# A change to a kernel

A Trainium2 kernel in raw Bass. Each change is traced through the code before it is run; then its result is given, and at the end why.

## The inputs

The reference program's inputs, by name, type and shape:

~~~text
x: float32 [6250, 256]
src: int32 [106250]
dst: int32 [106250]
edge_attr_128: float32 [106250, 128]
edge_weight1: float32 [106250, 1]
node_vec1: float32 [6250, 1]
node_vec1_n2: float32 [6250, 1]
L0_gnn_W1: float32 [256, 512]
L0_gnn_b1: float32 [512]
L0_gnn_g1: float32 [512]
L0_gnn_bt1: float32 [512]
L0_gnn_W2: float32 [512, 256]
L0_gnn_b2: float32 [256]
L0_gnn_g2: float32 [256]
L0_gnn_bt2: float32 [256]
L0_gnn_eps_gin: float32 []
L1_gnn_Wq: float32 [256, 256]
L1_gnn_bq: float32 [256]
L1_gnn_Wk: float32 [256, 256]
L1_gnn_bk: float32 [256]
L1_gnn_Wv: float32 [256, 256]
L1_gnn_bv: float32 [256]
L1_gnn_Wo: float32 [256, 256]
L1_gnn_bo: float32 [256]
L2_gnn_z_in: float32 [512, 256]
L2_gnn_z_out: float32 [512, 256]
L2_gnn_W_cent: float32 [1, 256]
L2_gnn_b_cent: float32 [256]
L2_gnn_W_vor: float32 [1, 256]
L2_gnn_b_vor: float32 [256]
L2_gnn_W_sum: float32 [128, 256]
L2_gnn_b_sum: float32 [256]
L3_gnn_W_in: float32 [256, 256]
L3_gnn_b_in: float32 [256]
L3_gnn_W_out: float32 [256, 256]
L3_gnn_b_out: float32 [256]
L3_gnn_W_ih: float32 [768, 512]
L3_gnn_b_ih: float32 [768]
L3_gnn_W_hh: float32 [768, 256]
L3_gnn_b_hh: float32 [768]
~~~

## The kernel

This version passes the check below. Parts that the changes do not touch are left out, as marked.

~~~python
import numpy as np
import concourse.bass as bass
from concourse import mybir
from contextlib import ExitStack
F32 = mybir.dt.float32
BF16 = mybir.dt.bfloat16
I32 = mybir.dt.int32
ALU = mybir.AluOpType
ACT = mybir.ActivationFunctionType
AX = mybir.AxisListType
P = 128
N, D, E, EA = 6250, 256, 106250, 128
HID = 2 * D
HEADS, HD = 8, 32
SCALE = 1.0 / float(np.sqrt(HD))
EPS = 1e-5
NW = -(-N // P)
NPAD = NW * P
TAIL = N - (NW - 1) * P
NC = -(-E // P) + 1
U = 16
IT = -(-(NC - 1 + NW - 1) // U)
STEPS = IT * U
ROWS = -(-STEPS // P) * P
RT = ROWS // P
HALF = U // 2
QUAD = 4
BEHIND = 8
AW = D + HEADS
GROUPS = P // HEADS
# ... lines 31 to 36 left out
BANKS = 4
BANK = 512
# ... lines 39 to 42 left out
OCT = 8
OCTS = NC // OCT
BIN_OCTS = STEPS // OCT
EW = EA + 1
ER = EA + 2
HALF_MLP = 12
# ... lines 49 to 55 stand in the diff
assert NC % OCT == 0 and STEPS % OCT == 0 and OCTS % 2 == 0
assert NC % U == 0 and NODE_BITS % U == U - 1
assert STEPS % GROUPS == 0 and STEPS >= NC - 1 + NW - 1 + 0
class Kit:
    pass
def sbuf(nc, ctx, name, shape, dt=F32):
    return ctx.enter_context(nc.sbuf_tensor(name, shape, dt))
class Arena:
    def __init__(self, region):
        self.region, self.at = region, 0
    def take(self, shape, dt=F32):
        words = int(np.prod(shape[1:])) * (2 if dt == BF16 else 4)
        words = -(-words // 4)
        part = self.region[0:shape[0], self.at:self.at + words]
        self.at += words
        assert self.at <= self.region.shape[1], (self.at, self.region.shape)
        if dt != F32:
            part = part.bitcast(dt)
        if len(shape) == 3:
            part = part.rearrange("p (a b) -> p a b", a=shape[1])
        if len(shape) == 4:
            part = part.rearrange("p (a b c) -> p a b c", a=shape[1], b=shape[2])
        return part
def psum(nc, ctx, name, shape, dt=F32):
    return ctx.enter_context(nc.psum_tensor(name, shape, dt))
def sems(nc, k, *names):
    new = [nc.alloc_semaphore(n) for n in names]
    k.stage_sems += new
    return new
# ... lines 85 to 102 left out
def relay_chunk(nc, sp, lasts, row, c, s_row, row0, s_here, s_sum, s_used):
    sp.wait_ge(s_row[c % U], row0 + 16 * (c // U + 1))
    sp.sem_inc(s_here, 1)
# ... lines 106 to 108 left out
def relay_used(nc, sp, lasts, row, c, s_sum, s_used):
# ... lines 110 to 112 left out
    sp.sem_inc(s_used, 1)
# ... lines 114 to 125 left out
def push(pe, k, spare):
    ones = k.ones.bitcast(BF16)
    pe.matmul(spare, ones[:, 0:1], ones[:, 0:1], start=True, stop=True)
def take_banks(act, k, ends, sums, width, place, s_sum, s_taken, s_free, turn=0):
    for w in range(NW):
        at = (w + 1 + turn) % BANKS * BANK
# ... lines 132 to 141 left out
        room = Arena(k.big[:, :])
# ... lines 143 to 290 left out
    hot = room.take([P, 2, OCT, NW], BF16)
    above = room.take([P, P], BF16)
    ones = room.take([P, 2], BF16)
# ... lines 294 to 297 left out
    room = k.binning
# ... lines 299 to 311 left out
    s_fill, s_filled, s_key, s_hot, s_counted, s_line, s_start, s_wins, s_spread, s_taken, s_row, s_wide = sems(
        nc, k, *(f"bp_{n}" for n in ("fill", "filled", "key", "hot", "counted", "line", "start", "wins", "spread",
                                     "taken", "row", "wide")))
    COUNT_AT, LINE_AT, PLACE_AT = 4, 424, 452
    work = Kit()
# ... lines 317 to 353 left out
        def step(s):
            if COUNT_AT + 2 <= s < COUNT_AT + 2 + 4 * OCTS and s % 4 == 2:
                count_bins((s - COUNT_AT - 2) // 4)
            if s == LINE_AT + 8:
                first_chunks()
            if s == LINE_AT + 16:
                windows()
            if PLACE_AT + 2 <= s < PLACE_AT + 2 + 4 * OCTS and s % 4 == 2:
                rank((s - PLACE_AT - 2) // 4)
# ... lines 363 to 426 left out
        def step(s):
            if COUNT_AT <= s < COUNT_AT + 4 * OCTS and s % 4 == 0:
                mark(0, (s - COUNT_AT) // 4)
            if s - LINE_AT in lines:
                lines[s - LINE_AT]()
            if PLACE_AT <= s < PLACE_AT + 4 * OCTS and s % 4 == 0:
                mark(1, (s - PLACE_AT) // 4)
                widen((s - PLACE_AT) // 4)
            if PLACE_AT + 5 <= s < PLACE_AT + 5 + 4 * OCTS and s % 4 == 1:
                place((s - PLACE_AT - 5) // 4)
# ... lines 437 to 439 left out
        at = k.place
        part = bin_i
# ... lines 442 to 450 left out
    work.fill, work.filled, work.tensor, work.vector, work.finish = fill_oct, filled, tensor, vector, finish
# ... lines 452 to 455 left out
        room = Arena(k.side)
# ... lines 457 to 462 left out
        s_zero, s_hot, s_sum, s_taken, s_free, s_here, s_used = sems(nc, k, *(f"l0_{n}" for n in (
            "zero", "hot", "sum", "taken", "free", "here", "used")))
        s_row, row0 = k.s_row, k.rows_before
        k.rows_before += NC
        work = bin_positions(nc, k, ctx, room)
# ... lines 468 to 510 left out
            def hot(s):
                if s >= HALF:
                    dve.wait_ge(s_sum, s + QUAD - HALF + 1)
                compare(dve, k, onehot[:, s % HALF:s % HALF + QUAD, :], None, k.dst[:, s:s + QUAD]).then_inc(s_hot, QUAD)
# ... lines 515 to 524 left out
def node_window(w):
    return bass.ds(w * D, D)
def sum_window(w, width=D):
    return bass.ds(w * AW, width)
def over_windows(engine, *stages, slots=2):
    lead = -(-(slots + max(lag for _, lag in stages)) // PLACES) * PLACES
    def place(n):
        for function, lag in stages:
            if 0 <= n - lag < NW:
                function(n - lag, (n - lag) % slots, TAIL if n - lag == NW - 1 else P)
    for n in range(lead):
        place(n)
    for turn in range(0, (NW - 1 - lead) // PLACES):
        for part in range(PLACES):
            for function, lag in stages:
                function(turn * PLACES + (lead + part - lag), (part - lag) % slots, P)
    for n in range(NW - 1, NW + max(lag for _, lag in stages)):
        place(n)
def early(w, n):
    return isinstance(w, int) and w < n
# ... lines 545 to 553 left out
        moments = fixed.take([P, 4, 2])
# ... lines 555 to 558 left out
        room = Arena(fixed.region[:, fixed.at:])
# ... lines 560 to 563 left out
        stats = room.take([P, 4, NW * 6])
        lines = room.take([P, 4, D])
        nodes_in = room.take([P, 2, NW])
        gates = room.take([P, 4, D])
        both = room.take([P, 2, D])
        zps = [psum(nc, ctx, f"gin_z{i}", [P, 512]) for i in range(2)]
        tps = [psum(nc, ctx, f"gin_t{i}", [P, 512]) for i in range(2)]
# ... lines 571 to 575 left out
        s_w, s_eps, s_z, s_zps, s_zt, s_t, s_stat, s_kept, s_norm1, s_root = sems(
            nc, k, *(f"gina_{n}" for n in ("w", "eps", "z", "zps", "zt", "t", "stat", "kept", "norm1", "root")))
        s_w2, s_act1, s_x, s_u, s_usum, s_usq, s_tot, s_row, s_bc, s_all, s_tick = sems(
            nc, k, *(f"ginb_{n}" for n in ("w", "act1", "x", "u", "usum", "usq", "tot", "row", "bc", "all", "tick")))
        s_line, s_gate, s_both, s_lines, s_cols = sems(nc, k, *(f"ng_{n}" for n in ("line", "gate", "both", "lines", "cols")))
# ... lines 581 to 605 left out
                def add_gates(w, slot, nodes):
                    pool.wait_ge(s_gate, w + 1)
                    if not early(w, 2):
                        pool.wait_ge(s_sent[slot], (w - slot) * 8)
                    pool.tensor_tensor(both[:, slot, :], gates[:, slot * 2, :], gates[:, slot * 2 + 1, :],
                                       ALU.add).then_inc(s_both, 1)
# ... lines 612 to 626 left out
                def measure(w, slot, nodes):
                    dve.wait_ge(s_kept, 2 * w + 2)
                    for m in range(4):
                        here = halves(w)[m // 2][:, m % 2 * P:m % 2 * P + nodes]
                        ins = dve.bn_stats(stats[:, m, bass.ds(w * 6, 6)], here)
                    ins.then_inc(s_stat, 1)
# ... lines 633 to 659 left out
                def turn(w, slot, nodes):
                    pe.wait_ge(s_z, w + 1)
                    if not early(w, 2):
                        pe.wait_ge(s_zt, w - 1)
                    for c in range(2):
                        ins = pe.transpose(zps[slot][:, c * P:(c + 1) * P], z[:, slot, c * P:(c + 1) * P], k.ident[:, :])
                    ins.then_inc(s_zps, 1)
# ... lines 667 to 683 left out
                def copy_turned(w, slot, nodes):
                    act.wait_ge(s_zps, w + 1)
                    if not early(w, 2):
                        act.wait_ge(s_t, w - 1)
                    act.copy(zt[:, slot, :], zps[slot][:, 0:D]).then_inc(s_zt, 1)
# ... lines 689 to 695 left out
        room = Arena(fixed.region[:, fixed.at:])
# ... lines 697 to 701 left out
        part = room.take([P, 2, D])
# ... lines 703 to 796 left out
        room = Arena(k.sims[:, 2 * D:])
# ... lines 798 to 801 left out
        turned = room.take([P, 2, D])
        kv = room.take([P, 2, 2 * D])
        part = room.take([P, 2, D])
        stats = room.take([P, 2 * 9])
# ... lines 806 to 809 left out
        s_w, s_part, s_res, s_mom, s_root, s_inv, s_new, s_kept, s_zps, s_zt, s_qkv, s_kv, s_tick = sems(
            nc, k, *(f"qkv_{n}" for n in ("w", "part", "res", "mom", "root", "inv", "new", "kept", "zps", "zt", "qkv",
                                          "kv", "tick")))
        s_out = sems(nc, k, "qkv_out0", "qkv_out1")
# ... lines 814 to 839 left out
            def measure(w, slot, nodes):
                dve.wait_ge(s_res, w * 2 + 1)
                row_moments(dve, k, part[:, slot, :], stats[:, slot * 9:slot * 9 + 9], s_res, w * 2 + 1).then_inc(s_mom, 1)
# ... lines 843 to 877 left out
            def turn(w, slot, nodes):
                pe.wait_ge(s_new, w + 3)
                pe.wait_ge(s_zt, w + 1)
                for c in range(2):
                    ins = pe.transpose(zps[slot][:, c * P:(c + 1) * P], new[:, slot, c * P:(c + 1) * P], k.ident[:, :])
                ins.then_inc(s_zps, 1)
            def project(w, slot, nodes):
                pe.wait_ge(s_zt, w + 3)
                if isinstance(w, int) and w < 2:
                    pass
                else:
                    pe.wait_ge(s_kv, w - 1)
                for c in range(2):
                    pe.matmul(qps[slot][:, 0:D], turned[:, slot, c * P:(c + 1) * P], wq[:, c, :], start=(c == 0),
                              stop=(c == 1))
                for c in range(2):
                    ins = pe.matmul(kps[slot][:, :], turned[:, slot, c * P:(c + 1) * P], wkv[:, c, :], start=(c == 0),
                                    stop=(c == 1))
                ins.then_inc(s_qkv, 1)
# ... lines 897 to 912 left out
def edge_scores(nc, k):
    with ExitStack() as ctx:
        room = Arena(k.acc)
# ... lines 916 to 986 left out
        def _(dve):
            def hot(q):
                dve.wait_ge(s_wide, q + 1)
                if q >= 2:
                    dve.wait_ge(s_q, 4 + (q - 1) * QUAD)
                at = q * QUAD % HALF
                dve.tensor_scalar(onehot[:, at:at + QUAD, :].rearrange("p s e -> p (s e)"), pps[q % 2][:, :],
                                  k.iota_col[:, 0:1], None, ALU.is_equal).then_inc(s_hot, QUAD)
# ... lines 995 to 999 left out
            def heads(it, u):
                dve.wait_ge(s_prod, it * U + (U + u + 1))
                at = (it * U + u) * HEADS
# ... lines 1003 to 1016 left out
def load_oct(engine, k, g):
    if g >= 2:
        engine.wait_ge(k.s_spread[g % 2], 16 * OCT * (g // 2))
    engine.dma_start(k.staging[:, g % 2, :, :].rearrange("p r d -> p (r d)"),
                     k.edge_rows[:, g * OCT * ER:(g + 1) * OCT * ER]).then_inc(k.s_staged[g % 2], 16)
# ... lines 1022 to 1028 left out
        pool.indirect_dma_start(k.bin_rows, bass.IndirectOffsetOnAxis(ap=k.place[:, c:c + 1], axis=0),
                                k.staging[:, g % 2, j, :], None).then_inc(k.s_spread[g % 2], 16)
def softmax_weights(nc, k):
    T = 5
    STEPS_OF_SCAN = (9, 17)
    with ExitStack() as ctx:
        room = Arena(k.big[:, :])
# ... lines 1036 to 1047 left out
        tps = [psum(nc, ctx, f"sm_t{i}", [P, P]) for i in range(T)]
        rps = psum(nc, ctx, "sm_r", [1, 2, P])
        cps = psum(nc, ctx, "sm_c", [P, 2])
        s_key, s_mask, s_stage, s_turn, s_in, s_c, s_edge, s_row, s_col, s_back, s_bturn, s_out = sems(
# ... lines 1052 to 1087 left out
        def _(pe):
            pe.sem_inc(s_turn, T)
            def turn(base):
                for it in range(0, GS // T):
                    for u in range(T):
                        pe.wait_ge(s_stage, it * T + (base + T + u + 1))
                        pe.wait_ge(s_in if base == 0 else s_out, it * T + (u + 1))
                        pe.transpose(tps[u][:, :], stage[:, u, :], k.ident[:, :]).then_inc(s_turn, 1)
            def edges(n):
# ... lines 1097 to 1100 left out
                pe.matmul(cps[:, n:n + 1], row_in[:, :], k.ones[0:1, 0:1], start=True, stop=True).then_inc(s_row, 1)
# ... lines 1102 to 1106 left out
        def _(dve):
# ... lines 1108 to 1113 left out
            dve.tensor_scalar(neg[:, :], neg[:, :], -BIG, None, ALU.mult).then_inc(s_mask, 1)
# ... lines 1115 to 1118 left out
            dve.sem_inc(s_in, T)
            for it in range(0, GS // T):
                for u in range(T):
                    dve.wait_ge(s_turn, it * T + (T + u + 1))
                    dve.tensor_scalar(three[:, bass.ds(it * T * P + u * P, P)], tps[u][:, :], 1.0, None,
                                      ALU.mult).then_inc(s_in, 1)
            done = [0]
            c = lambda: dve.wait_ge(s_c, done[0])
            def next_c(ins):
                ins.then_inc(s_c, 1)
                done[0] += 1
            def scan(n, out, near, data, tail):
# ... lines 1131 to 1140 left out
                first = 0 if n == 0 else GROUPS - 1
                next_c(dve.memset(by_head(row_open)[:, :, first:first + 1], LOW))
# ... lines 1143 to 1161 left out
            assert done[0] == STEPS_OF_SCAN[0], done
            scan(1, three, drop[:, 1:SCAN + 1], one, slice(0, 1))
            assert done[0] == STEPS_OF_SCAN[1], done
            dve.sem_inc(s_out, T)
            for it in range(0, GS // T):
                for u in range(T):
                    here = sims[:, bass.ds(it * T + u, 1), :, :].rearrange("p j g h -> p (j g) h")
# ... lines 1169 to 1177 stand in the diff
        zeros = room.take([1, BANK])
        sums = psum(nc, ctx, "ws_sums", [P, BANKS * BANK])
# ... lines 1180 to 1188 stand in the diff
                    sp.wait_ge(s_weight, s + QUAD - U)
                sp.dma_start(ring[:, u:u + QUAD, :], k.v_edge[s * P:(s + QUAD) * P, :].rearrange(
                    "(s p) d -> p s d", p=P)).then_inc(s_v[u // QUAD], 16)
# ... lines 1192 to 1201 stand in the diff
                spread_oct(pool, k, g)
            for n in range(2):
                pool.wait_ge(k.s_spread[n], 16 * OCT * OCTS // 2)
        @block.tensor
        def _(pe):
            pe.wait_ge(s_zeros, 1)
            clear_banks(pe, k, sums, zeros, s_sum, s_free)
            for s in range(STEPS):
# ... lines 1210 to 1212 left out
                    pe.wait_ge(s_weight, s + QUAD)
                    pe.wait_ge(s_hot, s + QUAD)
                    pe.wait_ge(s_side, s + QUAD)
# ... lines 1216 to 1221 stand in the diff
                if s >= HALF:
                    dve.wait_ge(s_sum, s + QUAD - HALF + 1)
                compare(dve, k, onehot[:, s % HALF:s % HALF + QUAD, :], None, k.dst[:, s:s + QUAD]).then_inc(s_hot, QUAD)
                dve.tensor_scalar(weighted[:, s % HALF:s % HALF + QUAD, D:], k.sims[:, s * HEADS:(s + QUAD) * HEADS].rearrange(
                    "p (s h) -> p s h", h=HEADS), 1.0, None, ALU.mult).then_inc(s_side, QUAD)
            def weigh(s):
# ... lines 1228 to 1231 left out
                weight = k.sims[:, s * HEADS:(s + QUAD) * HEADS].rearrange("p (s h) -> p s h", h=HEADS)
                dve.tensor_tensor(weighted[:, s % HALF:s % HALF + QUAD, 0:D].rearrange("p s (h d) -> p s h d", h=HEADS),
                                  ring[:, u:u + QUAD, :].rearrange("p s (h d) -> p s h d", h=HEADS),
                                  weight.unsqueeze(3).to_broadcast([P, QUAD, HEADS, HD]), ALU.mult).then_inc(s_weight, QUAD)
            dve.memset(zeros[:, :], 0.0).then_inc(s_zeros, 1)
# ... lines 1237 to 1363 stand in the diff
            for s in range(STEPS):
                q, r = s // OCT, s % OCT
                if s % U == 0:
                    node = load_steps(nc, pe, k.bin_win, s // U)
                if r == 0:
                    pe.wait_ge(s_in[q % RING], 16 * (q // RING + 1))
                if s % QUAD == 0:
                    pe.wait_ge(s_hot, s + QUAD)
# ... lines 1372 to 1380 stand in the diff
                dve.tensor_copy(source[:, q % 2, :], ring[:, q % RING, :, 0].bitcast(I32)).then_inc(s_src, 1)
                dve.tensor_copy(k.idx2[:, steps], ring[:, q % RING, :, 1].bitcast(I32)).then_inc(s_src, 1)
                dve.wait_ge(s_src, 2 * q + 1)
                dve.tensor_tensor(k.rel2[:, steps], source[:, q % 2, :], k.bin_base[:, steps], ALU.subtract).then_inc(s_rel, 1)
            def hot(s):
                dve.wait_ge(s_rel, s // OCT + 1)
                if s >= U:
                    dve.wait_ge(s_sum, s + QUAD - U + 1)
# ... lines 1389 to 1404 stand in the diff
        room = Arena(k.sims)
# ... lines 1406 to 1412 stand in the diff
        moments2 = room.take([P, S, 2])
        scale2 = room.take([P, S])
        shift2 = room.take([P, S])
        sets = Arena(k.side[:, NW * EW:NW * D - 4 * NW])
        attr = k.attr_acc.rearrange("p w d -> p (w d)")
        z = sets.take([P, S, D])
        b_sum = sets.take([P, D])
        part = sets.take([P, S, D])
        sps = [psum(nc, ctx, f"ac_s{i}", [P, 512]) for i in range(2)]
        pps = [psum(nc, ctx, f"ac_p{i}", [P, 512]) for i in range(2)]
        x = k.X.rearrange("p w d -> p (w d)")
        s_w, s_first, s_root1, s_two, s_stats, s_mom2, s_root2, s_inv2, s_shift2, s_new, s_sent = sems(
            nc, k, *(f"ac_{n}" for n in ("w", "first", "root1", "two", "stats", "mom2", "root2", "inv2", "shift2", "new",
# ... lines 1426 to 1432 stand in the diff
        @block.sync
# ... lines 1434 to 1447 stand in the diff
            def fetch(w, slot, nodes):
                pool.wait_ge(s_index, 1)
                if not early(w, S):
                    pool.wait_ge(s_proj, w - (S - 1))
                pool.indirect_dma_start(z[:, slot, :], None, a["L2_gnn_z_out"], bass.IndirectOffsetOnAxis(
# ... lines 1453 to 1463 stand in the diff
            pe.wait_ge(s_w, 16 * 2)
            def turn_banks(w, slot, nodes):
                if not early(w, 2):
                    pe.wait_ge(s_bturned, w - 1)
# ... lines 1468 to 1474 stand in the diff
                pe.matmul(out, sum_t[:, slot, :], w_sum[:, :], start=True, stop=False)
                pe.matmul(out, k.ident[:, :], z[:, slot, :], start=False, stop=True).then_inc(s_proj, 1)
            over(pe, (turn_banks, 0), (project_sums, 2))
        @block.scalar
        def _(act):
            act.wait_ge(s_first, 1)
            act.activation(scale1[:, :], k.moments1[:, :, 1], ACT.Sqrt, bias=quarter[:, 0:1], scale=0.25).then_inc(s_root1, 1)
            act.wait_ge(s_first, 3)
            def twice(w, slot, nodes):
                if not early(w, S):
                    act.wait_ge(s_new, w - (S - 1))
                act.activation(part[:, slot, :], x[:, node_window(w)], ACT.Identity, bias=shift1[:, w:w + 1],
                               scale=scale1[:, w:w + 1]).then_inc(s_two, 1)
            def copy_turned(w, slot, nodes):
                act.wait_ge(s_bturn, w + 1)
                if not early(w, S):
                    act.wait_ge(s_proj, w - (S - 1))
                act.copy(sum_t[:, slot, :], sps[slot % 2][:, 0:P]).then_inc(s_bturned, 1)
# ... lines 1493 to 1496 left out
            def close(w, slot, nodes):
                act.wait_ge(s_shift2, w + 1)
                act.activation(x[:, node_window(w)], part[:, slot, :], ACT.Identity, bias=shift2[:, slot:slot + 1],
                               scale=scale2[:, slot:slot + 1]).then_inc(s_new, 1)
            over(act, (close, 4), (copy_turned, 0), (second_root, 3), (twice, 0))
        @block.vector
        def _(dve):
            dve.tensor_scalar(quarter[:, :], k.eps[:, :], 0.25, None, ALU.mult).then_inc(s_first, 1)
            dve.tensor_copy(k.count_out[:, :], k.attr_acc[:, :, EA]).then_inc(s_count, 1)
            dve.wait_ge(s_count, 1)
            dve.tensor_scalar(k.degrees[:, 1, :], k.count_out[:, :], float(DEGMAX), None, ALU.min).then_inc(s_index, 1)
            dve.wait_ge(s_root1, 1)
            dve.reciprocal(scale1[:, :], scale1[:, :]).then_inc(s_first, 1)
            dve.wait_ge(s_first, 2)
            dve.scalar_tensor_tensor(out=shift1[:, :], in0=k.moments1[:, :, 0], scalar=-1.0, in1=scale1[:, :], op0=ALU.mult,
# ... lines 1512 to 1520 stand in the diff
                dve.wait_ge(s_proj, w + 1)
                dve.tensor_tensor(here, here, pps[slot % 2][:, 0:D], ALU.add).then_inc(s_term, 1)
            def measure(w, slot, nodes):
                dve.wait_ge(s_term, w + 1)
                dve.sem_inc(k.s_hold, 1)
                dve.bn_stats(stats[:, slot, :], part[:, slot, :]).then_inc(s_stats, 1)
            def second_moments(w, slot, nodes):
                dve.wait_ge(s_stats, w + 1)
                if not early(w, S):
                    dve.wait_ge(s_new, w - (S - 1))
                dve.sem_inc(k.s_hold, 1)
                dve.bn_aggr(moments2[:, slot, :], stats[:, slot, :]).then_inc(s_mom2, 1)
            def second_inverse(w, slot, nodes):
                dve.wait_ge(s_root2, w + 1)
                dve.reciprocal(scale2[:, slot:slot + 1], scale2[:, slot:slot + 1]).then_inc(s_inv2, 1)
            def second_shift(w, slot, nodes):
                dve.wait_ge(s_inv2, w + 1)
                dve.scalar_tensor_tensor(out=shift2[:, slot:slot + 1], in0=moments2[:, slot, 0:1], scalar=-1.0,
                                         in1=scale2[:, slot:slot + 1], op0=ALU.mult, op1=ALU.mult).then_inc(s_shift2, 1)
            over(dve, (count, 0), (second_inverse, 4), (add_terms, 3), (second_shift, 4), (measure, 3),
# ... lines 1541 to 1543 left out
def gate_weights(k):
    w = Kit()
    room = Arena(k.sims)
# ... lines 1547 to 1549 left out
    w.share = room.take([P, 2, NW])
    w.met = room.take([P, 2, NW])
    return w
def fold_weights(nc, k, a, gps):
    w = k.gate
    room = Arena(k.X.rearrange("p w d -> p (w d)"))
# ... lines 1556 to 1559 left out
    s_w, s_wide, s_mm, s_read, s_share = sems(nc, k, "fw_w", "fw_wide", "fw_mm", "fw_read", "fw_share")
    jobs = [(way, part) for way in range(2) for part in range(3)]
    work = Kit()
    def sync(sp):
        sp.dma_start(w_ih[:, :, :], a["w_ih_t"].rearrange("(c p) m -> p c m", p=P)).then_inc(s_w, 16)
        for n, name in enumerate(("in", "out")):
            sp.dma_start(w_dir[:, 2 * n:2 * n + 2, :],
                         a[f"L3_gnn_W_{name}"].rearrange("(c p) m -> p c m", p=P)).then_inc(s_w, 16)
            sp.dma_start(b_dir[:, 2 * n:2 * n + 2], a[f"L3_gnn_b_{name}"].rearrange("(c p) o -> p (c o)", p=P),
                         allow_slow_non_contiguous=True).then_inc(s_w, 16)
        sp.dma_start(w.hidden[:, :, :], a["w_hh_t"].rearrange("(c p) m -> p c m", p=P)).then_inc(s_w, 16)
    def tensor(pe):
        def step(t):
# ... lines 1573 to 1575 left out
            way, part = jobs[n]
            h, c = part_of // 2, part_of % 2
            lo, hi = ((0, 2 * D), (2 * D, H3))[h]
            if n == 0 and part_of == 0:
                pe.wait_ge(s_w, 16 * 6)
# ... lines 1581 to 1584 left out
            ins = pe.matmul(gps[h][:, 0:hi - lo], left, w_ih[:, way * 2 + c, lo:hi], start=(c == 0), stop=(c == 1))
            if c == 1:
                ins.then_inc(s_mm, 1)
        return step
    def vector(dve):
        def step(t):
# ... lines 1591 to 1603 left out
            if 0 <= n < len(jobs) and part_of in (3, 5):
                way, part = jobs[n]
# ... lines 1606 to 1611 left out
    work.sync, work.tensor, work.vector = sync, tensor, vector
    work.s_share = s_share
    return work
def gate_parts(nc, k, ctx, room):
# ... lines 1616 to 1618 left out
    turned = room.take([P, 4 * P])
    gates = room.take([P, 4 * D])
    bias = room.take([P, 4 * D])
    bias_hh = room.take([P, 2 * D])
    tps = psum(nc, ctx, "gp_t", [P, 512])
    gps = [psum(nc, ctx, f"gp_g{i}", [P, 512]) for i in range(2)]
    s_b, s_bias, s_rows, s_turn, s_turned, s_mm, s_gate, s_out = sems(
        nc, k, *(f"gp_{n}" for n in ("b", "bias", "rows", "turn", "turned", "mm", "gate", "out")))
    s_state = sems(nc, k, "gp_state0", "gp_state1")
    work = Kit()
# ... lines 1629 to 1643 left out
    def vector(dve, s_taken, s_share):
# ... lines 1645 to 1652 left out
        def step(it, u):
# ... lines 1654 to 1679 left out
    def tensor(pe):
        def step(it, u):
            if u == 4:
# ... lines 1683 to 1686 left out
                for n in range(4):
                    left = rows if n < 2 else state[:, it % 2, :]
                    ins = pe.transpose(tps[:, n * P:(n + 1) * P], left[:, n % 2 * P:(n % 2 + 1) * P], k.ident[:, :])
                ins.then_inc(s_turn, 1)
            if 6 <= u < 14:
# ... lines 1692 to 1698 left out
                if bank == 0:
                    ins = pe.matmul(gps[0][:, :], left, right[:, 0:2 * D], start=(c == 0), stop=(c == 3))
                else:
                    at = 0 if c < 2 else D
# ... lines 1703 to 1706 left out
    work.load_bias, work.sync, work.vector, work.tensor, work.gps = load_bias, sync, vector, tensor, gps
# ... lines 1708 to 1710 left out
        room = Arena(k.side)
# ... lines 1712 to 1718 left out
        s_zeros, s_hot, s_sum, s_taken, s_free, s_lasts, s_here, s_used = sems(nc, k, *(f"l3_{n}" for n in (
            "zeros", "hot", "sum", "taken", "free", "lasts", "here", "used")))
# ... lines 1721 to 1723 left out
        work = gate_parts(nc, k, ctx, room)
# ... lines 1725 to 1784 left out
            def hot(t):
                node = (k.dst if t < STEPS else k.rel2)[:, t % STEPS:t % STEPS + QUAD]
                if t >= HALF:
                    dve.wait_ge(s_sum, t + QUAD - HALF + 1)
                compare(dve, k, onehot[:, t % HALF:t % HALF + QUAD, :], None, node).then_inc(s_hot, QUAD)
# ... lines 1790 to 1800 left out
def gru_close(nc, k, a):
    w = k.gate
    S = 4
    GROUP = 4
    with ExitStack() as ctx:
        room = Arena(k.side)
# ... lines 1807 to 1809 left out
        gates = room.take([P, S, 4 * D])
        part = room.take([P, S, D])
        stats = room.take([P, S * 6])
        moments_now = room.take([P, S * 2])
        moments = room.take([P, NW, 2])
        root = room.take([P, NW])
        tps = [psum(nc, ctx, f"gr_t{i}", [P, 512]) for i in range(2)]
# ... lines 1817 to 1819 left out
        s_mean, s_turn, s_turned, s_mm, s_gate, s_cand, s_tanh, s_new, s_mom, s_kept, s_root, s_inv, s_done, \
            s_out, s_both, s_reset, s_mixed, s_full = sems(nc, k, *(f"gr_{n}" for n in (
# ... lines 1822 to 1825 left out
        over = lambda engine, *stages: over_windows(engine, *stages, slots=S)
        turns = lambda w_, slot: (w_ - slot) * (32 // S)
        @block.sync
        def _(sp):
            def load(w_, slot, nodes):
                if not early(w_, S):
                    sp.wait_ge(s_mom, w_ - (S - 1))
                sp.dma_start(gates[:, slot, :],
                             k.gate_rows[bass.ds(w_ * P, P), :]).then_inc(s_in[slot], 16)
                sp.dma_start(old[:, slot, :], k.x3_rows[bass.ds(w_ * P, P), :]).then_inc(s_in[slot], 16)
# ... lines 1836 to 1844 left out
        def _(pe):
            def turn(w_, slot, nodes):
                pe.wait_ge(s_mean, w_ + 1)
                if not early(w_, 2):
                    pe.wait_ge(s_turned, w_ - 1)
                for c in range(2):
                    ins = pe.transpose(tps[slot % 2][:, c * P:(c + 1) * P], mean[:, slot, c * P:(c + 1) * P], k.ident[:, :])
                ins.then_inc(s_turn, 1)
            def products(w_, slot, nodes):
                pe.wait_ge(s_turned, w_ + 1)
                for lo, hi, used in ((0, 2 * D, s_both), (2 * D, H3, s_cand)):
# ... lines 1856 to 1858 left out
                    for c in range(2):
                        ins = pe.matmul(out, mean_t[:, slot, c * P:(c + 1) * P], w.ways[:, 2 + c, lo:hi], start=(c == 0),
# ... lines 1861 to 1864 left out
        def _(act):
# ... lines 1866 to 1871 left out
            def copy_turned(w_, slot, nodes):
                act.wait_ge(s_turn, w_ + 1)
                if not early(w_, S):
                    act.wait_ge(s_mm, w_ * 2 - (2 * S - 2))
                act.copy(mean_t[:, slot, :], tps[slot % 2][:, 0:D]).then_inc(s_turned, 1)
# ... lines 1877 to 1886 left out
        def _(pool):
# ... lines 1888 to 1891 left out
            def mix(w_, slot, nodes):
                here = part[:, slot, :]
# ... lines 1894 to 1899 left out
        def _(dve):
# ... lines 1901 to 1933 left out
            for n in range(NW):
                dve.tensor_scalar(x[:, n * D:(n + 1) * D], x[:, n * D:(n + 1) * D], moments[:, n, 0:1], root[:, n:n + 1],
                                  ALU.subtract, ALU.mult).then_inc(s_done, 1)
def build(nc, k, a):
    with ExitStack() as ctx:
        k.ctx = ctx
# ... lines 1940 to 1945 left out
        k.node_gates = dram("node_gates", [NPAD, D]).ap()
# ... lines 1947 to 1952 left out
        k.X = k.xs[:, :, :]
        k.big = sbuf(nc, ctx, "big", [P, NW * AW + NW * D])
        k.acc = k.big[:, 0:NW * AW]
        k.side = k.big[:, NW * AW:NW * AW + NW * D]
        k.sims = sbuf(nc, ctx, "sims", [P, STEPS * HEADS])[:, :]
        k.dst = sbuf(nc, ctx, "dst_tab", [P, ROWS])
        k.count_in = sbuf(nc, ctx, "count_in", [P, NW])
        k.count_out = sbuf(nc, ctx, "count_out", [P, NW])
# ... lines 1961 to 1969 left out
        k.binning = Arena(k.sims)
# ... lines 1971 to 1973 left out
        k.attr_acc = k.side[:, 0:NW * EW].rearrange("p (w d) -> p w d", d=EW)
        k.moments1 = k.side[:, NW * D - 2 * NW:].rearrange("p (w m) -> p w m", m=2)
        k.degrees = k.side[:, NW * D - 4 * NW:NW * D - 2 * NW].bitcast(I32).rearrange("p (n w) -> p n w", n=2)
        k.ident = sbuf(nc, ctx, "ident", [P, P])
        k.ones = sbuf(nc, ctx, "ones", [P, P])
# ... lines 1979 to 1986 left out
        k.s_hold = nc.alloc_semaphore("s_hold")
        k.s_row = [nc.alloc_semaphore(f"s_row{u}") for u in range(U)]
        k.gate_bias = (a["L3_gnn_b_ih"], a["L3_gnn_b_hh"])
        k.s_z = [nc.alloc_semaphore(f"s_z{i}") for i in range(4)]
        k.s_staged = [nc.alloc_semaphore(f"s_staged{n}") for n in range(2)]
        k.s_spread = [nc.alloc_semaphore(f"s_spread{n}") for n in range(2)]
# ... lines 1993 to 1999 left out
        end_stage(nc, k)
        edge_scores(nc, k)
# ... lines 2002 to 2008 stand in the diff
        attend_close(nc, k, a)
        end_stage(nc, k)
# ... lines 2011 to 2018 left out
def kernel(**inputs):
# ... lines 2020 to 2030 left out
    lay["edges"] = np.concatenate(bits + [padded(host["edge_attr_128"], (P * NC, EA), 0)], axis=1).reshape(P, NC * ER)
# ... lines 2032 to 2057 left out
~~~

## The check

Each version is built for the chip and then run in the instruction-level simulator with its race detector on. The run must end, and the outputs must be finite and agree with the reference within bounds. A version can fail by a data race, a semaphore race, a deadlock, NaN or inf, wrong values, a read of memory that it has not written, or a refusal by the build. The simulator fills memory that was never written with NaN and refuses most reads of bytes that still belong to an earlier tile.

## Change 1, to the kernel above

~~~diff
--- before.py
+++ after.py
@@ -49,7 +49,7 @@
 MLP_OCTS = 2 * HALF_MLP
 PROJECT_OCTS = MLP_OCTS + (NW - 1) // OCT
 EARLY_OCTS = PROJECT_OCTS + 3
-WS_PACE = 12
+WS_PACE = 15
 DEGMAX = 511
 assert (NW - 1 - 4) % 4 == 0
 assert NW <= NODE_BITS and STEPS + 1 <= STEP_BITS
@@ -1169,9 +1169,81 @@
                     dve.wait_ge(s_turn, it * T + (GS + T + u + 1))
                     dve.tensor_tensor(here, here, tps[u][:, :].rearrange("p (g h) -> p g h", g=GROUPS),
                                       ALU.subtract).then_inc(s_out, 1)
-def weighted_sums(nc, k):
+def attend_first(nc, k, a, ctx, room, s_taken):
+    S = 4
+    wo = room.take([P, 2, D])
+    bo = room.take([1, D])
+    share = room.take([P, NW, HEADS])
+    agg = room.take([P, S, D])
+    agg_t = room.take([P, S, D])
+    stats = room.take([P, S, 6])
+    tps = [psum(nc, ctx, f"af_t{i}", [P, 512]) for i in range(2)]
+    ops = [psum(nc, ctx, f"af_o{i}", [P, 512]) for i in range(2)]
+    x = k.X.rearrange("p w d -> p (w d)")
+    s_w, s_share, s_agg, s_turn, s_turned, s_out, s_part = sems(nc, k, *(
+        f"af_{n}" for n in ("w", "share", "agg", "turn", "turned", "out", "part")))
+    over = lambda engine, *stages: over_windows(engine, *stages, slots=S)
+    work = Kit()
+    def load(sp):
+        sp.dma_start(wo[:, :, :], a["wo_t"].rearrange("(c p) m -> p c m", p=P)).then_inc(s_w, 16)
+        sp.dma_start(bo[:, :], a["L1_gnn_bo"]).then_inc(s_w, 16)
+    def tensor(pe):
+        pe.wait_ge(s_w, 32)
+        def turn(w, slot, nodes):
+            pe.wait_ge(s_agg, w + 1)
+            if not early(w, 2):
+                pe.wait_ge(s_turned, w - 1)
+            for c in range(2):
+                ins = pe.transpose(tps[slot % 2][:, c * P:(c + 1) * P], agg[:, slot, c * P:(c + 1) * P], k.ident[:, :])
+            ins.then_inc(s_turn, 1)
+        def project(w, slot, nodes):
+            pe.wait_ge(s_turned, w + 1)
+            if not early(w, 2):
+                pe.wait_ge(s_part, (w - 2) * 2 + 1)
+            out = ops[slot % 2][:, 0:D]
+            for c in range(2):
+                pe.matmul(out, agg_t[:, slot, c * P:(c + 1) * P], wo[:, c, :], start=(c == 0), stop=False)
+            pe.matmul(out, k.ones[0:1, :], bo[:, :], start=False, stop=True).then_inc(s_out, 1)
+        over(pe, (turn, 0), (project, 1))
+    def scalar(act):
+        def copy_turned(w, slot, nodes):
+            act.wait_ge(s_turn, w + 1)
+            if not early(w, S):
+                act.wait_ge(s_out, w - (S - 1))
+            act.copy(agg_t[:, slot, :], tps[slot % 2][:, 0:D]).then_inc(s_turned, 1)
+        over(act, (copy_turned, 0))
+    def vector(dve):
+        dve.wait_ge(s_taken, NW)
+        dve.tensor_scalar(share[:, :, :], k.acc.rearrange("p (w d) -> p w d", d=AW)[:, :, D:], 0.5, None,
+                          ALU.max).then_inc(s_share, 1)
+        dve.wait_ge(s_share, 1)
+        dve.reciprocal(share[:, :, :], share[:, :, :]).then_inc(s_share, 1)
+        dve.wait_ge(s_share, 2)
+        def divide(w, slot, nodes):
+            if not early(w, S):
+                dve.wait_ge(s_turn, w - (S - 1))
+            shares = share.rearrange("p w h -> p (w h)")[:, bass.ds(w * HEADS, HEADS)]
+            dve.tensor_tensor(agg[:, slot, :].rearrange("p (h d) -> p h d", h=HEADS),
+                              k.acc[:, sum_window(w)].rearrange("p (h d) -> p h d", h=HEADS),
+                              shares.unsqueeze(2).to_broadcast([P, HEADS, HD]), ALU.mult).then_inc(s_agg, 1)
+        def add(w, slot, nodes):
+            here = x[:, node_window(w)]
+            dve.wait_ge(s_out, w + 1)
+            dve.tensor_tensor(here, ops[slot % 2][:, 0:D], here, ALU.add).then_inc(s_part, 1)
+        def measure(w, slot, nodes):
+            dve.wait_ge(s_part, w * 2 + 1)
+            dve.sem_inc(k.s_hold, 1)
+            dve.bn_stats(stats[:, slot, :], x[:, node_window(w)]).then_inc(s_part, 1)
+        def moments(w, slot, nodes):
+            dve.wait_ge(s_part, w * 2 + 2)
+            dve.sem_inc(k.s_hold, 1)
+            dve.bn_aggr(k.moments1[:, w, :], stats[:, slot, :])
+        over(dve, (add, 2), (divide, 0), (measure, 2), (moments, 2))
+    work.load, work.tensor, work.scalar, work.vector = load, tensor, scalar, vector
+    return work
+def weighted_sums(nc, k, a):
     with ExitStack() as ctx:
-        room = Arena(k.side)
+        room = Arena(k.side[:, 0:NW * D - 4 * NW])
         ring = room.take([P, U, D])
         weighted = room.take([P, HALF, AW])
         onehot = room.take([P, HALF, P])
@@ -1180,9 +1252,11 @@
         s_zeros, s_hot, s_weight, s_side, s_sum, s_taken, s_free = sems(
             nc, k, *(f"ws_{n}" for n in ("zeros", "hot", "weight", "side", "sum", "taken", "free")))
         s_v = sems(nc, k, *(f"ws_v{q}" for q in range(U // 2)))
+        first = attend_first(nc, k, a, ctx, room, s_taken)
         block = ctx.enter_context(nc.Block())
         @block.sync
         def _(sp):
+            first.load(sp)
             for s in range(0, STEPS, QUAD):
                 u = s % U
                 if s >= U:
@@ -1192,10 +1266,13 @@
                 for n in range(s // WS_PACE, (s + QUAD) // WS_PACE):
                     if EARLY_OCTS + 2 + n < OCTS:
                         load_oct(sp, k, EARLY_OCTS + 2 + n)
+            for g in range(EARLY_OCTS + 2 + STEPS // WS_PACE, OCTS):
+                load_oct(sp, k, g)
         @block.scalar
         def _(act):
             take_banks(act, k, load_ends(nc, act, k.ends), sums, AW, lambda w: k.acc[:, sum_window(w, AW)],
                        s_sum, s_taken, s_free)
+            first.scalar(act)
         @block.gpsimd
         def _(pool):
             for g in range(EARLY_OCTS, OCTS):
@@ -1216,6 +1293,7 @@
                 pe.wait_ge(s_free, node[s % U] & NODE_BITS)
                 pe.matmul(sums[:, bank_of(node[s % U], AW)], onehot[:, s % HALF, :], weighted[:, s % HALF, :],
                           start=False, stop=True, skip_group_check=True).then_inc(s_sum, 1)
+            first.tensor(pe)
         @block.vector
         def _(dve):
             def hot(s):
@@ -1237,127 +1315,65 @@
             for s in range(0, STEPS, QUAD):
                 hot(s)
                 weigh(s)
-TURN = 17
-DIVIDE_AT, TURN_AT, TURNED_AT, PROJECT_AT, ADD_AT, STATS_AT, MOMENTS_AT = 0, 2, 6, 10, 13, 14, 16
-assert NW * TURN <= STEPS
-def attend_first(nc, k, a, ctx):
-    room = Arena(k.side[:, NW * EW:NW * D - 4 * NW])
-    wo = room.take([P, 2, D])
-    bo = room.take([1, D])
-    share = room.take([P, NW, HEADS])
-    agg = room.take([P, 2, D])
-    agg_t = room.take([P, 2, D])
-    stats = room.take([P, 2, 6])
-    tps = [psum(nc, ctx, f"af_t{i}", [P, 512]) for i in range(2)]
-    ops = [psum(nc, ctx, f"af_o{i}", [P, 512]) for i in range(2)]
-    x = k.X.rearrange("p w d -> p (w d)")
-    s_w, s_share, s_index, s_agg, s_turn, s_turned, s_out, s_part, s_fetched = sems(nc, k, *(
-        f"af_{n}" for n in ("w", "share", "index", "agg", "turn", "turned", "out", "part", "fetched")))
-    work = Kit()
-    def load(sp):
-        sp.dma_start(wo[:, :, :], a["wo_t"].rearrange("(c p) m -> p c m", p=P)).then_inc(s_w, 16)
-        sp.dma_start(bo[:, :], a["L1_gnn_bo"]).then_inc(s_w, 16)
-    def pool(pool):
-        pool.wait_ge(s_index, 1)
-        for w in range(NW):
-            pool.wait_ge(s_agg, w + 1)
-            pool.indirect_dma_start(k.acc[:, sum_window(w)], None, a["L2_gnn_z_in"], bass.IndirectOffsetOnAxis(
-                ap=k.degrees[:, 0, w:w + 1], axis=0)).then_inc(s_fetched, 16)
-        pool.wait_ge(s_fetched, 16 * NW)
-    def tensor(pe):
-        pe.wait_ge(s_w, 32)
-        def step(s):
-            w, at = s // TURN, s % TURN
-            if w < NW and at == TURN_AT:
-                pe.wait_ge(s_agg, w + 1)
-                if w >= 2:
-                    pe.wait_ge(s_turned, w - 1)
-                for c in range(2):
-                    ins = pe.transpose(tps[w % 2][:, c * P:(c + 1) * P], agg[:, w % 2, c * P:(c + 1) * P], k.ident[:, :])
-                ins.then_inc(s_turn, 1)
-            if w < NW and at == PROJECT_AT:
-                pe.wait_ge(s_turned, w + 1)
-                if w >= 2:
-                    pe.wait_ge(s_part, (w - 2) * 2 + 1)
-                out = ops[w % 2][:, 0:D]
-                for c in range(2):
-                    pe.matmul(out, agg_t[:, w % 2, c * P:(c + 1) * P], wo[:, c, :], start=(c == 0), stop=False)
-                pe.matmul(out, k.ones[0:1, :], bo[:, :], start=False, stop=True).then_inc(s_out, 1)
-        return step
-    def vector(dve):
-        dve.tensor_scalar(share[:, :, :], k.acc.rearrange("p (w d) -> p w d", d=AW)[:, :, D:], 0.5, None,
-                          ALU.max).then_inc(s_share, 1)
-        dve.tensor_scalar(k.degrees[:, 0, :], k.count_in[:, :], float(DEGMAX), None, ALU.min).then_inc(s_index, 1)
-        dve.wait_ge(s_share, 1)
-        dve.reciprocal(share[:, :, :], share[:, :, :]).then_inc(s_share, 1)
-        dve.wait_ge(s_share, 2)
-        def step(s):
-            w, at = s // TURN, s % TURN
-            if w >= NW:
-                return
-            slot = w % 2
-            if at == DIVIDE_AT:
-                if w >= 2:
-                    dve.wait_ge(s_turn, w - 1)
-                dve.tensor_tensor(agg[:, slot, :].rearrange("p (h d) -> p h d", h=HEADS),
-                                  k.acc[:, sum_window(w)].rearrange("p (h d) -> p h d", h=HEADS),
-                                  share[:, w, :].unsqueeze(2).to_broadcast([P, HEADS, HD]), ALU.mult).then_inc(s_agg, 1)
-            if at == TURNED_AT:
-                dve.wait_ge(s_turn, w + 1)
-                if w >= 2:
-                    dve.wait_ge(s_out, w - 1)
-                dve.tensor_copy(agg_t[:, slot, :], tps[slot][:, 0:D]).then_inc(s_turned, 1)
-            if at == ADD_AT:
-                dve.wait_ge(s_out, w + 1)
-                dve.tensor_tensor(x[:, node_window(w)], ops[slot][:, 0:D], x[:, node_window(w)], ALU.add).then_inc(s_part, 1)
-            if at == STATS_AT:
-                dve.wait_ge(s_part, w * 2 + 1)
-                dve.sem_inc(k.s_hold, 1)
-                dve.bn_stats(stats[:, slot, :], x[:, node_window(w)]).then_inc(s_part, 1)
-            if at == MOMENTS_AT:
-                dve.wait_ge(s_part, w * 2 + 2)
-                dve.sem_inc(k.s_hold, 1)
-                dve.bn_aggr(k.moments1[:, w, :], stats[:, slot, :])
-        return step
-    work.load, work.pool, work.tensor, work.vector = load, pool, tensor, vector
-    return work
+            first.vector(dve)
 def attr_sums(nc, k, a):
     RING = 4
-    LEAD = 2 * QUAD
+    SETS = 4
+    OCTS_OF = 2
     with ExitStack() as ctx:
         room = Arena(k.sims)
         ring = room.take([P, RING, OCT * (EW + 2)]).rearrange("p n (r d) -> p n r d", r=OCT)
         onehot = room.take([P, U, P])
         source = room.take([P, 2, OCT])
         zeros = room.take([1, BANK])
+        gates = Arena(k.side[:, NW * EW:NW * D - 4 * NW]).take([P, SETS, D])
         sums = psum(nc, ctx, "as_sums", [P, BANKS * BANK])
         s_zeros, s_one, s_src, s_rel, s_hot, s_sum, s_taken, s_free, s_sources = sems(
             nc, k, *(f"as_{n}" for n in ("zeros", "one", "src", "rel", "hot", "sum", "taken", "free", "sources")))
+        s_index, s_summed = sems(nc, k, "as_index", "as_summed")
+        s_gate = sems(nc, k, *(f"as_gate{n}" for n in range(SETS)))
+        s_z = sems(nc, k, *(f"as_z{n}" for n in range(SETS)))
         s_in = sems(nc, k, *(f"as_in{n}" for n in range(RING)))
         acc = k.attr_acc.rearrange("p w d -> p (w d)")
-        first = attend_first(nc, k, a, ctx)
         block = ctx.enter_context(nc.Block())
         @block.sync
         def _(sp):
-            first.load(sp)
+            def load_gates(w):
+                if w >= SETS:
+                    sp.wait_ge(s_summed, w - (SETS - 1))
+                sp.dma_start(gates[:, w % SETS, :], k.node_gates[w * P:(w + 1) * P, :]).then_inc(s_gate[w % SETS], 16)
             for q in range(BIN_OCTS):
                 if q >= RING:
                     sp.wait_ge(s_sum, (q - RING + 1) * OCT + 1)
                     sp.wait_ge(s_src, 2 * (q - RING + 1))
                 sp.dma_start(ring[:, q % RING, :, 0:ER], k.bin_rows[q * OCT * P:(q + 1) * OCT * P, :].rearrange(
                     "(p r) d -> p r d", p=P)).then_inc(s_in[q % RING], 16)
+                if q % OCTS_OF == OCTS_OF - 1 and q // OCTS_OF < NW:
+                    load_gates(q // OCTS_OF)
             sp.dma_start(k.idx[:, 0:NC], k.src_cols).then_inc(s_sources, 16)
             sp.wait_ge(s_sources, 16)
         @block.gpsimd
         def _(pool):
-            first.pool(pool)
+            AHEAD = 2
+            def add_gates(w):
+                here = k.acc[:, sum_window(w)]
+                pool.wait_ge(s_z[w % SETS], 16 * (w // SETS + 1))
+                pool.wait_ge(s_gate[w % SETS], 16 * (w // SETS + 1))
+                pool.tensor_tensor(here, here, gates[:, w % SETS, :], ALU.add).then_inc(s_summed, 1)
+            pool.wait_ge(s_index, 1)
+            for w in range(NW):
+                pool.indirect_dma_start(k.acc[:, sum_window(w)], None, a["L2_gnn_z_in"], bass.IndirectOffsetOnAxis(
+                    ap=k.degrees[:, 0, w:w + 1], axis=0)).then_inc(s_z[w % SETS], 16)
+                if w >= AHEAD:
+                    add_gates(w - AHEAD)
+            for w in range(NW - AHEAD, NW):
+                add_gates(w)
         @block.scalar
         def _(act):
             take_banks(act, k, load_ends(nc, act, k.bin_ends), sums, EW, lambda w: acc[:, w * EW:(w + 1) * EW],
                        s_sum, s_taken, s_free)
         @block.tensor
         def _(pe):
-            beside = first.tensor(pe)
             pe.wait_ge(s_zeros, 1)
             clear_banks(pe, k, sums, zeros, s_sum, s_free)
             pe.wait_ge(s_one, 1)
@@ -1372,9 +1388,9 @@
                 pe.wait_ge(s_free, node[s % U] & NODE_BITS)
                 pe.matmul(sums[:, bank_of(node[s % U], EW)], onehot[:, s % U, :], ring[:, q % RING, r, 2:2 + EW],
                           start=False, stop=True, skip_group_check=True).then_inc(s_sum, 1)
-                beside(s)
         @block.vector
         def _(dve):
+            dve.tensor_scalar(k.degrees[:, 0, :], k.count_in[:, :], float(DEGMAX), None, ALU.min).then_inc(s_index, 1)
             def tables(q):
                 steps = slice(q * OCT, (q + 1) * OCT)
                 dve.wait_ge(s_in[q % RING], 16 * (q // RING + 1))
@@ -1389,16 +1405,10 @@
                 compare(dve, k, onehot[:, s % U:s % U + QUAD, :], None, k.rel2[:, s:s + QUAD]).then_inc(s_hot, QUAD)
             dve.memset(ring[:, :, :, ER:ER + 1], 1.0).then_inc(s_one, 1)
             dve.memset(zeros[:, :], 0.0).then_inc(s_zeros, 1)
-            tables(0)
-            for s in range(0, LEAD, QUAD):
+            for s in range(0, STEPS, QUAD):
+                if s % OCT == 0:
+                    tables(s // OCT)
                 hot(s)
-            beside = first.vector(dve)
-            for s in range(STEPS):
-                if s % QUAD == 0 and s + LEAD < STEPS:
-                    if (s + LEAD) % OCT == 0:
-                        tables((s + LEAD) // OCT)
-                    hot(s + LEAD)
-                beside(s)
 def attend_close(nc, k, a):
     S = 4
     with ExitStack() as ctx:
@@ -1406,7 +1416,6 @@
         w_sum = room.take([P, D])
         sum_t = room.take([P, S, P])
         stats = room.take([P, S, 6])
-        gates = room.take([P, S, D])
         quarter = room.take([P, 1])
         scale1 = room.take([P, NW])
         shift1 = room.take([P, NW])
@@ -1426,7 +1435,6 @@
                                          "sent")))
         s_count, s_index, s_bturn, s_bturned, s_proj, s_term, s_fetched = sems(
             nc, k, *(f"nt_{n}" for n in ("count", "index", "turn", "turned", "proj", "term", "fetched")))
-        s_gate = sems(nc, k, *(f"nt_gate{i}" for i in range(S)))
         block = ctx.enter_context(nc.Block())
         over = lambda engine, *stages: over_windows(engine, *stages, slots=S)
         turns = lambda w, slot, per: (w - slot) * (16 * per // S)
@@ -1434,14 +1442,10 @@
         def _(sp):
             sp.dma_start(w_sum, a["L2_gnn_W_sum"]).then_inc(s_w, 16)
             sp.dma_start(b_sum, a["L2_gnn_b_sum"].to_broadcast([P, D])).then_inc(s_w, 16)
-            def load(w, slot, nodes):
-                if not early(w, S):
-                    sp.wait_ge(s_proj, w - (S - 1))
-                sp.dma_start(gates[:, slot, :], k.node_gates[bass.ds(w * P, P), :]).then_inc(s_gate[slot], 16)
             def send(w, slot, nodes):
                 sp.wait_ge(s_new, w + 1)
                 sp.dma_start(k.x3_rows[bass.ds(w * P, P), :], x[:, node_window(w)]).then_inc(s_sent, 16)
-            over(sp, (load, 0), (send, 6))
+            over(sp, (send, 6))
             sp.wait_ge(s_sent, 16 * NW)
         @block.gpsimd
         def _(pool):
@@ -1453,11 +1457,9 @@
                     ap=k.degrees[:, 1, w:w + 1], axis=0)).then_inc(k.s_z[slot], 16)
             def add_fetched(w, slot, nodes):
                 here = z[:, slot, :]
+                pool.wait_ge(s_count, w + 2)
                 pool.wait_ge(k.s_z[slot], turns(w, slot, 1) + 16)
                 pool.tensor_tensor(here, here, k.acc[:, sum_window(w)], ALU.add).then_inc(s_fetched, 1)
-                pool.wait_ge(s_count, w + 2)
-                pool.wait_ge(s_fetched, w * 2 + 1)
-                pool.tensor_tensor(here, here, gates[:, slot, :], ALU.add).then_inc(s_fetched, 1)
             over(pool, (fetch, 0), (add_fetched, 1))
         @block.tensor
         def _(pe):
@@ -1468,7 +1470,7 @@
                 pe.transpose(sps[slot % 2][:, 0:P], attr[:, w * EW:w * EW + EA], k.ident[:, :]).then_inc(s_bturn, 1)
             def project_sums(w, slot, nodes):
                 pe.wait_ge(s_bturned, w + 1)
-                pe.wait_ge(s_fetched, w * 2 + 2)
+                pe.wait_ge(s_fetched, w + 1)
                 if not early(w, 2):
                     pe.wait_ge(s_term, w - 1)
                 out = pps[slot % 2][:, 0:D]
@@ -1512,9 +1514,9 @@
                                      op1=ALU.mult).then_inc(s_first, 1)
             dve.wait_ge(s_w, 16 * 2)
             def count(w, slot, nodes):
-                dve.wait_ge(s_gate[slot], turns(w, slot, 1) + 16)
-                dve.scalar_tensor_tensor(out=gates[:, slot, :], in0=b_sum, scalar=k.count_out[:, w:w + 1],
-                                         in1=gates[:, slot, :], op0=ALU.mult, op1=ALU.add).then_inc(s_count, 1)
+                here = k.acc[:, sum_window(w)]
+                dve.scalar_tensor_tensor(out=here, in0=b_sum, scalar=k.count_out[:, w:w + 1], in1=here, op0=ALU.mult,
+                                         op1=ALU.add).then_inc(s_count, 1)
             def add_terms(w, slot, nodes):
                 here = part[:, slot, :]
                 dve.wait_ge(s_two, w + 1)
@@ -2002,7 +2004,7 @@
         end_stage(nc, k)
         softmax_weights(nc, k)
         end_stage(nc, k)
-        weighted_sums(nc, k)
+        weighted_sums(nc, k, a)
         end_stage(nc, k)
         attr_sums(nc, k, a)
         end_stage(nc, k)
~~~

### Trace

1. Diff, hunk by hunk.
 - `WS_PACE` goes from 12 to 15, which sets at which steps the octs of `k.staging` are loaded during `weighted_sums`.
 - `attend_first` moves before `weighted_sums`. It has four slots for `agg`, `agg_t` and `stats`, two `tps` and two `ops` banks, and the `af_*` semaphores. ScalarE now copies `agg_t`.
 - `weighted_sums` has its room cut to `k.side[:, 0:NW * D - 4 * NW]`, and `first.load/scalar/tensor/vector` are added, along with a trailing `load_oct` loop.
 - `attr_sums` loses the attention work. It gains `gates` (four slots), `s_index`, `s_summed`, `s_gate`, `s_z`, gate loads on SP, and fetch plus add on Pool. VectorE's `LEAD` goes.
 - `attend_close` loses `gates` and its load. `count` now updates `k.acc`, and `add_fetched` makes one add with one increment.
 - The call passes `a`.

2. Constants. NW = 49, NC = 832, IT = 55, STEPS = 880, OCTS = 104 and BIN_OCTS = 110. MLP_OCTS = 24, PROJECT_OCTS = 24 + 6 = 30 and EARLY_OCTS = 33.

3. Does the new pace skip an oct? `range(s // WS_PACE, (s + QUAD) // WS_PACE)` joins end to end: s = 8 gives nothing, s = 12 gives n = 0, and s = 876 gives 58 to 58, so nothing. 880 // 15 = 58, so n = 0..57 loads octs 35..92. The new loop starts at 33 + 2 + 58 = 93 and ends at 103, so each oct is loaded once. `load_oct` waits for the spread of oct g-2, and Pool's oct loop waits on nothing printed from PE or VectorE. No cycle appears.

4. Space in the `weighted_sums` room, in words. `ring` 4096, `weighted` 8·264 = 2112, `onehot` 1024 and `zeros` 512 make 7744 if all are fp32. `wo` 512, `bo` 256, `share` 392, `agg` 1024, `agg_t` 1024 and `stats` 24 make 3232. The total is 10976 against 12544 - 196 = 12348. `k.degrees` starts at 12348 and `k.moments1` at 12446, so the write `k.moments1[:, w, :]` misses `ring` and the others.

5. PSUM. `sums` is 4·512 fp32 = 4 banks, plus two `tps` and two `ops`, which makes 8. The Trainium skill's PSUM page gives 8 banks per partition, so this fits exactly.

6. Is `k.acc` complete when `share` reads it? VectorE runs `dve.wait_ge(s_taken, NW)`. ScalarE fills the windows in `take_banks`, whose increment lines are left out; the printed head loops over NW windows. If each gives one increment, 49 means all. PE enters `first.tensor` after all 880 steps, and ScalarE enters `first.scalar` after its last bank, so no engine holds back work that `s_taken` needs.

7. Window schedule. `PLACES` is left out; the assertion `(NW - 1 - 4) % 4 == 0` suggests 4. With it, VectorE's lead is ceil(6/4)·4 = 8, PE's is 8 and ScalarE's is 4. 48-8 = 40 and 48-4 = 44 divide by 4. For lag 2 the steady part ends at w = 45 and the tail n = 48..50 gives 46, 47 and 48. Slots equal w % 4, so `slot % 2` is w % 2.

8. Are slots reused too early? At w = 20:
 - `divide` waits `s_turn >= 17`, so the transpose of 16 is done before `agg[0]` is rewritten.
 - `turn` waits `s_turned >= 19`, so the copy of 18 has left `tps[0]`.
 - `copy_turned` waits `s_out >= 17`, so the projection of 16 has read `agg_t[0]`.
 - `project` waits `s_part >= 37`, which is the add of 18.
 `s_part` goes 2w+1 at `add` and 2w+2 at `measure`, in turn. `moments` waits for 2w+2 before the next add is issued. Each shared bank is guarded, so no PSUM collision follows.

9. Can the three engines block one another? VectorE at n runs `add(n-2)`, needing `project(n-2)`, which PE reaches at its iteration n-1 after `turn(n-1)`. That turn needs `agg` n-1, which was divided in VectorE's iteration n-1. At n = 2, PE does turn 0, turn 1 and project 0 from divides 0 and 1. At the tail, n = 50 needs project 48, already reachable. There is no cycle.

10. Same-engine dependences on VectorE. `share` is chained by `s_share` 1 and 2. `bn_stats` waits for the add and `bn_aggr` waits for `bn_stats`, as the Vector page's read-after-write warning requires. A `stats` slot returns after four windows, with later waits on later VectorE work between. The last `bn_aggr` has no increment. Its readers are in `attend_close`, two stage ends later; `end_stage` is left out.

11. Operands. `shares` slices 8 columns at w·8 and broadcasts to [P, 8, 32]. `add` has one PSUM input. `wo` and `bo` are two DMAs on `s_w`, waited at the full 32. All are legal.

12. Pool in `attr_sums`. Fetch w signals `s_z[w % 4]`. Before issuing w = 6, iteration 4 has run `add_gates(2)`, which waited `s_z[2] >= 16`. Only one DMA per semaphore is therefore in flight, and fetch 6 brings 32, which `add_gates(6)` awaits. The tail adds 47 and 48; 48 waits 16·13 on slot 0, whose windows 0, 4..48 number 13. `k.degrees[:, 0, :]` is written before `s_index`. The Pool add has only SBUF operands.

13. Gate loads. Odd q from 1 to 97 gives w = 0..48. w = 4 waits `s_summed >= 1`, so `add_gates(0)` has read slot 0, and the `s_gate[0]` increments are likewise never two in flight. Pool itself waits on neither PE nor `s_in`, and the gates that `add_gates(w - 4)` needs were loaded earlier in SP's own order, so SP waiting on it closes no loop. `gates` starts at word 6321, just after `attr_acc`, and ends at 7345. `k.node_gates` was already an input of `attend_close`; neither changed stage writes it. Its writer's lines are left out.

14. Is `k.acc` overwritten too early? The last attention read, `divide(48)`, is now in the previous stage. `add(48)` waits on results derived from it, so that stage cannot finish first. The old `s_agg` wait is not needed for the fetch.

15. VectorE order in `attr_sums`. `tables(q)` precedes `hot(8q)`. At s = 16, `hot` waits `s_sum >= 9`. Counting one from `clear_banks`, as the passing code does, that covers matmuls 0..7, where only 0..3 share the slots by arithmetic s+4-16+1 = 5.

16. Correction to step 15. The wait is `s + QUAD - U + 1` = 16 + 4 - 16 + 1 = 5, which covers exactly matmuls 0..3 after the clearing increment. PE can issue those from hots already made. At q = 4, SP waits `s_sum >= 9` and `s_src >= 2`, both reachable from octs 0 and 1.

17. `attend_close`. `s_count` is 1 after `count_out`, then w+2 after `count(w)`, and Pool waits for w+2 before reading that `k.acc` window. `b_sum` is covered by `s_w >= 32`. `s_fetched` is now one per window, and PE waits w+1. `z` reuse still waits `s_proj`. SP with `(send, 6)` alone has lead 12 and 36 remaining, divisible by 4. The sum is still z_out + z_in + gate + b_sum·count, as before. `s_gate` has no printed use left.

18. Weighing. No fault is reached. The riskiest new access is VectorE's read of `k.acc` in the same stage that ScalarE fills it, closed by `dve.wait_ge(s_taken, NW)` if one increment falls per window. Next is Pool's in-place add on a fetched window, closed by the `s_z` and `s_gate` waits. The left-out bodies of `take_banks` and `end_stage` keep some doubt. The forecast is a pass.

Verdict before the run: it passes the check (chance of passing: 86 in 100).

### Result

The version passed the check. It also gave the right result on a Trainium2 chip.

## Why change 1 passed

A near version failed with a data race:

~~~text
RaceCondition: Single-core race (core 0)
READ(big) without proper synchronization with prior op WRITE(big) that updates s_z0 to 224, but this READ only waited on s_z0 >= 208. The prior op is SDMA packets on SWDGE queue 0 (qPoolDynamic) engines 0,1,2,3,4,5,6,7,8,9,10,11,12,13,14,15 (#2607 on engine 0).
Prior Instruction I-107323 :  PL DMACopy out=[dt.float32@big_set+19257:[[25480, 128], [1, 256]]] in=[dt.float32@in_L2_gnn_z_out_set:[[256, 512], [1, 256]], dt.int32@big_set+25333:[[25480, 128], [1, 1]], R[Pool_last_index_107321]] queue=qPoolDynamic mode=Copy oob_is_err=True cce_op=AluOpType.bypass single_packet=False ant_dge_precooked=False  update:S[s_z0]+=16
[cut]
~~~

From that version to this one:

~~~diff
--- before.py
+++ after.py
@@ -1333,4 +1333,5 @@
         s_index, s_summed = sems(nc, k, "as_index", "as_summed")
         s_gate = sems(nc, k, *(f"as_gate{n}" for n in range(SETS)))
+        s_z = sems(nc, k, *(f"as_z{n}" for n in range(SETS)))
         s_in = sems(nc, k, *(f"as_in{n}" for n in range(RING)))
         acc = k.attr_acc.rearrange("p w d -> p (w d)")
@@ -1357,5 +1358,5 @@
             def add_gates(w):
                 here = k.acc[:, sum_window(w)]
-                pool.wait_ge(k.s_z[w % SETS], 16 * (w // SETS + 1))
+                pool.wait_ge(s_z[w % SETS], 16 * (w // SETS + 1))
                 pool.wait_ge(s_gate[w % SETS], 16 * (w // SETS + 1))
                 pool.tensor_tensor(here, here, gates[:, w % SETS, :], ALU.add).then_inc(s_summed, 1)
@@ -1363,5 +1364,5 @@
             for w in range(NW):
                 pool.indirect_dma_start(k.acc[:, sum_window(w)], None, a["L2_gnn_z_in"], bass.IndirectOffsetOnAxis(
-                    ap=k.degrees[:, 0, w:w + 1], axis=0)).then_inc(k.s_z[w % SETS], 16)
+                    ap=k.degrees[:, 0, w:w + 1], axis=0)).then_inc(s_z[w % SETS], 16)
                 if w >= AHEAD:
                     add_gates(w - AHEAD)
~~~

The place where it could most easily have broken is the naming of the fetch semaphores in `attr_sums`. Pool signals the stage's own `s_z`, made by `sems(nc, k, *(f"as_z{n}" for n in range(SETS)))`. This leaves the build-wide `k.s_z` for `attend_close`, where Pool waits `k.s_z[slot]` for `turns(w, slot, 1) + 16`, which is 16 at window 0.

The near version used `k.s_z` in both stages. Slot 0 serves windows 0, 4, ..., 48, so 13 fetches leave s_z0 at 208. The message shows the next one, a fetch from `L2_gnn_z_out`, raising it to 224. Its output offset 19257 is 12936 + 6321, which is `z` slot 0. Its index offset 25333 is `k.degrees[:, 1, 0]`. The wait for 16 was already met, so a read of `big`, likely the first `add_fetched`, was ordered only after 208.

The deciding rule comes from the code and the message: a wait counted from zero orders nothing new if the semaphore enters the stage at or above the value waited for. The DMA page adds that only the full increment means the data has landed.

Inside `attr_sums`, `add_gates` waits `s_z` and `s_gate` before its sum. Attention's last read of `k.acc` now belongs to the previous stage, so the old `s_agg` guard is not missed.

The trace in hindsight. The forecast was right. Step 12 decided most of it: it counted the fetches within `attr_sums`, 13 on slot 0 and 208 in all, and found one in flight per semaphore. It never asked whether that count carries into `attend_close`. Step 17 closed that stage with "`z` reuse still waits `s_proj`" and left out the `k.s_z[slot]` wait that broke in the near version. One number is false: step 15's "At s = 16, `hot` waits `s_sum >= 9`"; the value is 16 + 4 - 16 + 1 = 5, as step 16 corrected. Step 7 guessed `PLACES`. Steps 6, 10 and 13 rested partly on left-out lines: `take_banks`, `end_stage` and the writer of `k.node_gates`. The pass and the correct chip result settle those doubts for this version.

To carry over. When indirect fetches move into an earlier stage, check whether their completion semaphore belongs to that stage or is also waited on later with thresholds counted from zero. If it is, give the stage its own semaphore, as here, or carry its final count into every wait of the later stage.
